# A change to a kernel

A Trainium2 kernel in raw Bass for eight cores. Each change is traced through the code before it is run; then its result is given, and at the end why.

## The inputs

From the reference program:

~~~python
kernel_name = 'mk_prb_d1_jaxref_2048_968005'
def setup_inputs(seed: int = 0):
    np.random.seed(seed)
    _w = jnp.asarray
    def _L0_attn_setup():
        import jax, jax.numpy as jnp
        import numpy as np
        HIDDEN = 2048
        INTER = 4096
        KCONV = 4096
        DT_RANK = 128
        SSM_N = 16
        B_SZ, SEQ = (2, 4096)
        key = jax.random.key(seed)
        ks = jax.random.split(key, 8)
        s = 0.02
        return {'hidden_states': jax.random.normal(ks[0], (B_SZ, SEQ, HIDDEN), jnp.float32), 'W_in': jax.random.normal(ks[1], (2 * INTER, HIDDEN), jnp.float32) * s, 'conv_w': jax.random.normal(ks[2], (INTER, KCONV), jnp.float32) * s, 'W_x': jax.random.normal(ks[3], (DT_RANK + 2 * SSM_N, INTER), jnp.float32) * s, 'W_dt': jax.random.normal(ks[4], (INTER, DT_RANK), jnp.float32) * s, 'b_dt': jax.random.normal(ks[5], (INTER,), jnp.float32) * s, 'D': jnp.ones((INTER,), jnp.float32), 'W_out': jax.random.normal(ks[6], (HIDDEN, INTER), jnp.float32) * s}
    _L0_attn_in = _L0_attn_setup()
    def _L0_ffn_setup():
        import jax, jax.numpy as jnp
        import numpy as np
        B, P = (32, 256)
        DIMS = [2048, 4096, 4096, 2048]
        key = jax.random.key(seed)
        ks = jax.random.split(key, 7)
        def lin(k, fan_out, fan_in):
            s = 1.0 / np.sqrt(fan_in)
            return jax.random.uniform(k, (fan_out, fan_in), jnp.float32, -s, s)
        return {'classifier_input': jax.random.normal(ks[0], (B, P, DIMS[0]), jnp.float32), 'W1': lin(ks[1], DIMS[1], DIMS[0]), 'b1': jax.random.uniform(ks[2], (DIMS[1],), jnp.float32, -0.02, 0.02), 'W2': lin(ks[3], DIMS[2], DIMS[1]), 'b2': jax.random.uniform(ks[4], (DIMS[2],), jnp.float32, -0.02, 0.02), 'W3': lin(ks[5], DIMS[3], DIMS[2]), 'b3': jax.random.uniform(ks[6], (DIMS[3],), jnp.float32, -0.02, 0.02)}
    _L0_ffn_in = _L0_ffn_setup()
    _d = {
        "L0_attn_hidden_states": _L0_attn_in["hidden_states"],
        "L0_attn_W_in": _L0_attn_in["W_in"],
        "L0_attn_conv_w": _L0_attn_in["conv_w"],
        "L0_attn_W_x": _L0_attn_in["W_x"],
        "L0_attn_W_dt": _L0_attn_in["W_dt"],
        "L0_attn_b_dt": _L0_attn_in["b_dt"],
        "L0_attn_D": _L0_attn_in["D"],
        "L0_attn_W_out": _L0_attn_in["W_out"],
        "L0_ffn_W1": _L0_ffn_in["W1"],
        "L0_ffn_b1": _L0_ffn_in["b1"],
        "L0_ffn_W2": _L0_ffn_in["W2"],
        "L0_ffn_b2": _L0_ffn_in["b2"],
        "L0_ffn_W3": _L0_ffn_in["W3"],
        "L0_ffn_b3": _L0_ffn_in["b3"],
    }
    _x0 = _d["L0_attn_hidden_states"]
    _d["L0_attn_hidden_states"] = jax.random.normal(jax.random.fold_in(jax.random.key(seed), 1), (1, 8192, 2048), dtype=_x0.dtype)
    del _x0
    return _d
~~~

## The kernel

This version passes the check below. Parts that the changes do not touch are left out, as marked.

~~~python
import numpy as np
import ml_dtypes
from contextlib import ExitStack
import concourse.bass as bass
import concourse.mybir as mybir
from concourse.bass_utils import run_bass_kernel_spmd
F32 = mybir.dt.float32
F16 = mybir.dt.float16
BF16 = mybir.dt.bfloat16
AF = mybir.ActivationFunctionType
ALU = mybir.AluOpType
HID = 2048
INTER = 4096
SEQ = 8192
N_CORES = 8
TC = SEQ // N_CORES
NT = TC // 128
TH = 512
NPAIR = 16
WNAME = ["WX", "WZ", "W1", "WC", "W2", "WO", "W3"]
KTILES = [8, 8, 8, 16, 16, 16, 16]
PAIRS = [16, 16, 16, 16, 16, 8, 8]
BASE = [0, 16, 32, 48, 64, 80, 88]
KIND = ["copy", "silu", "relu", "gate", "relu", "out", "out"]
DST = ["X1S", "ZS", "H1S", "GS", "H2S"]
SRC = {3: "X1S", 4: "H1S", 5: "GS", 6: "H2S"}
NG = sum(PAIRS)
L = NG - 1
G16 = BASE[3]
GO = BASE[5]
BLK = {"11": 0, "22": 1, "12": 2, "21": 3}
XSUM = {1: ("11", "22", ALU.add), 3: ("12", "22", ALU.subtract), 4: ("21", "11", ALU.subtract),
        6: ("12", "11", ALU.add), 7: ("21", "22", ALU.add)}
WSUM = {5: (0, 1, ALU.add), 2: (2, 3, ALU.add), 1: (0, 3, ALU.add),
        6: (2, 0, ALU.subtract), 7: (1, 3, ALU.subtract)}
LAND = {"22": 5, "11": 2, "12": 6, "21": 7}
SLOT = {3: {5: 4, 2: 5, 1: 0, 6: 6, 7: 3, 3: 1, 4: 2}}
for _s in (4, 5, 6):
    _c = SLOT[_s - 1]
    SLOT[_s] = {5: _c[5], 2: _c[2], 1: _c[1], 6: _c[3], 7: _c[4], 3: _c[6], 4: _c[7]}
TR_ORDER = [(j, q) for j in range(NT) for q in ((0, 1) if j < 4 else (1, 0))]
TR_NO = {jq: i + 1 for i, jq in enumerate(TR_ORDER)}
TR_BANK = {(0, 0): 0, (0, 1): 1, (1, 0): 2, (1, 1): 3, (2, 0): 4, (2, 1): 5, (3, 0): 6, (3, 1): 7,
# ... lines 44 to 51 stand in the diff
    return sum(g >= b for b in BASE) - 1
def raw_base(g):
    return (g % 6) * 4096
def raw_sem(g):
    return 2 * (g % 6)
def raw_val(g):
    return 16 * (g // 6 + 1)
def done(g):
    return g - 1
Q0, Q1, QL = 2, G16 // 2 - 1, NG // 2 - 1
QFIRST = [b // 2 for b in BASE[3:]]
INNER = (5, 2, 1)
DEEP = (5, 2, 1)
A_OF = {1: ("A", 0), 2: ("A", 1), 3: ("S", 3), 4: ("A", 3), 5: ("S", 0), 6: ("S", 1), 7: ("S", 2)}
B_OF = {1: ("B", 0, 0), 2: ("B", 1, 0), 3: ("B", 1, 1), 4: ("T", 3), 5: ("T", 0), 6: ("T", 1), 7: ("T", 2)}
IN_ORDER = {1: 1, 3: 2, 2: 3, 4: 4}
HOME = {5: (0, 3), 2: (1, 4), 1: (2, 5)}
SCRATCH = {5: 6, 1: 6, 2: 7}
def nested(m, q):
    if q <= Q1:
        return q >= Q0
    since = q - max(f for f in QFIRST if f <= q)
# ... lines 74 to 90 left out
WSLOT = {}
for _q in range(G16 // 2, QL + 1):
# ... lines 93 to 95 left out
    else:
        if _q == G16 // 2 + 1:
            _new = dict(zip([(_a, 0), (_a, 1), (_b, 0), (_b, 1)], range(8, 12)))
        else:
            _new = {(_a, 0): WSLOT[(_b - 4, 2)], (_a, 1): WSLOT[(_a - 4, 0)],
                    (_b, 0): WSLOT[(_b - 4, 0)], (_b, 1): WSLOT[(_b - 4, 1)]}
        _new.update({(_a, 2): WSLOT[(_a - 2, 3)], (_a, 3): WSLOT[(_b - 2, 3)],
                     (_b, 2): WSLOT[(_a - 2, 2)], (_b, 3): WSLOT[(_a - 2, 1)]})
    WSLOT.update(_new)
WLOAD = {}
_n = [G16 // 6] * 12
for _q in range(G16 // 2, QL + 1):
    for _i in (0, 1, 2, 3):
        for _g in (2 * _q, 2 * _q + 1):
            _n[WSLOT[(_g, _i)]] += 1
            WLOAD[(_g, _i)] = _n[WSLOT[(_g, _i)]]
# ... lines 112 to 122 left out
UNO = {u: n for n, u in enumerate(USES)}
def first(n):
    q, m, i = USES[n]
    return q - max(f for f in QFIRST if f <= q) == (1 if m == 1 else 2)
# ... lines 127 to 133 left out
def first_use(m, i, q):
    return UNO[(max(f for f in QFIRST if f <= q) + (1 if m == 1 else 2), m, i)]
# ... lines 136 to 156 left out
def build_program():
    nc = bass.Bass("TRN2", target_bir_lowering=False)
    dram = {}
    def din(name, shape, dt):
        dram[name] = nc.dram_tensor(name, shape, dt, kind="ExternalInput")
    din("X", [TC, HID], F32)
    din("XT", [HID, TC], F32)
    for w, nk, np_ in zip(WNAME, KTILES, PAIRS):
        din(w, [128, np_ * 4 * nk * 128], F16)
    din("CONST", [128, 113], F32)
    din("IDH", [128, 128], BF16)
    dram["OUT"] = nc.dram_tensor("OUT", [HID, TC], F32, kind="ExternalOutput")
    dram["TS"] = nc.dram_tensor("TS", [128, 9 * 2048], BF16, kind="Internal")
    for name in DST:
        dram[name] = nc.dram_tensor(name, [128, 4 * 16 * TH], BF16, kind="Internal")
    with ExitStack() as ctx:
        def sb(name, cols, dt):
            return ctx.enter_context(nc.sbuf_tensor(name, [128, cols], dt))
        def sem(name):
            return ctx.enter_context(nc.semaphore(name))
        sF = sb("sF", 7 * 8192, BF16)
        sW = sb("sW", 9 * 4096, F16)
        sM = sb("sM", 5120, F32)
        sST = sb("sST", NT * 32, F32)
        sCN = sb("sCN", 113, F32)
        sID = sb("sID", 128, BF16)
        sP5 = sb("sP5", 512, F32)
# ... lines 184 to 189 stand in the diff
        s_blk = {b: sem(f"blk{b}") for b in BLK}
        s_next = {b: sem(f"next{b}") for b in BLK}
        s_z = [sem(f"z{i}") for i in range(3)]
        s_st = [sem(f"st{i}") for i in range(3)]
        s_xcopy = sem("xcopy")
        s_res = [sem(f"res{u}") for u in range(2)]
        s_ring = [sem(f"ring{i}") for i in range(8)]
        s_end = [sem(f"end{u}") for u in range(2)]
        s_tr, s_std = sem("tr"), sem("std")
        s_m = {m: sem(f"m{m}") for m in (5, 2, 1, 3, 4, 6, 7)}
        s_ia = {m: sem(f"ia{m}") for m in INNER}
        s_ib = {m: sem(f"ib{m}") for m in INNER}
        s_ic = {m: sem(f"ic{m}") for m in INNER}
        s_id = {m: sem(f"id{m}") for m in INNER}
        s_bn, s_mean, s_neg = sem("bn"), sem("mean"), sem("neg")
        s_normd, s_evd = sem("normd"), sem("evd")
        s_w = {m: sem(f"w{m}") for m in (5, 2, 1, 6, 7)}
        s_ws = {m: sem(f"ws{m}") for m in INNER}
        s_xt = {m: sem(f"xt{m}") for m in INNER}
        s_i12 = {m: sem(f"i12_{m}") for m in INNER}
        s_i22 = {m: sem(f"i22_{m}") for m in INNER}
        s_f = {m: sem(f"f{m}") for m in (1, 3, 4, 6, 7)}
        s_d, s_e, s_c22, s_c11 = sem("d"), sem("e"), sem("c22"), sem("c11")
        s_gate = {b: sem(f"gate{b}") for b in BLK}
        s_resadd = sem("resadd")
        s_ln, s_rstd, s_nmr = sem("ln"), sem("rstd"), sem("nmr")
        s_norma, s_eva, s_open = sem("norma"), sem("eva"), sem("open")
        s_s2 = sem("s2")
        s_i11 = {m: sem(f"i11_{m}") for m in INNER}
        s_i21 = {m: sem(f"i21_{m}") for m in INNER}
        s_out = {b: sem(f"out{b}") for b in BLK}
# ... lines 221 to 235 left out
        def xt(j):
            if j < 6:
                return f_f32(4 + j // 2, j % 2)
            return sW[:, (j - 2) * 4096:(j - 1) * 4096].bitcast(F32)
        def xtm(j):
            return sM[:, (j % 4) * 1024:(j % 4 + 1) * 1024].bitcast(BF16)
        def stat(j, a, b):
            return sST[:, j * 32 + a:j * 32 + b]
# ... lines 244 to 254 left out
        def blk(g, i):
            c0 = WSLOT[(g, i)] * 2048
# ... lines 257 to 281 left out
        def ts_at(m, i):
            c0 = (INNER.index(m) * 3 + i - 2) * 2048
            return dram["TS"][:, c0:c0 + 2048]
# ... lines 285 to 304 left out
        def act_rows(name, p):
            return dram[name][:, :].rearrange("p (b k t) -> p b k t", b=4, k=16)[:, :, p, :]
        def out_at(g, b):
            r0 = (int(b[0]) - 1) * 1024 + (g - BASE[layer(g)]) * 128
            c0 = (int(b[1]) - 1) * 512
            return dram["OUT"][r0:r0 + 128, c0:c0 + 512]
        def whole(e, m, g):
            if nested(m, g // 2):
                e.wait_ge((s_ic, s_id)[g % 2][m], nth(m, g // 2))
            else:
                e.wait_ge(s_m[m], plain(m, g))
        def landed(e, s, b):
            if s == 3:
                e.wait_ge(s_blk[b], 16)
            else:
                e.wait_ge(s_next[b], 16 * (s - 3))
        def buffer_free(e, k):
            q, m, i = USES[k]
            e.wait_ge({2: s_ib, 3: s_ic, 4: s_id}[i][m], nth(m, q))
            if stored(k):
                e.wait_ge(s_ts[k % 4], 16 * store_count(k))
            made = [XNO[(q, m, j)] for j in (3, 4) if i == 2 and (q, m, j) in XNO]
            if made:
# ... lines 328 to 333 stand in the diff
                c0 = ((g - BASE[layer(g)]) * 4 + 2 * a) * n
                e.dma_start(sW[:, raw_base(g) + 2 * a * n:raw_base(g) + (2 * a + 2) * n],
                            dram[WNAME[layer(g)]][:, c0:c0 + 2 * n]).then_inc(s_wr[raw_sem(g) + a], 16)
            for j in range(4):
                load_x(j)
            load_w(0, 0)
            load_w(0, 1)
            load_x(4)
            load_x(5)
            load_w(1, 0)
            load_w(1, 1)
            load_x(6)
            load_x(7)
            for g in (2, 3):
                load_w(g, 0)
                load_w(g, 1)
            e.wait_ge(s_norma, NORM_A[6])
            load_w(4, 0)
            load_w(4, 1)
            e.wait_ge(s_normd, NORM_D[(7, 0)])
            load_w(5, 0)
            load_w(5, 1)
# ... lines 356 to 363 left out
            def load_block(g, i):
                c0 = ((g - BASE[layer(g)]) * 4 + i) * 2048
                e.dma_start(blk(g, i), dram[WNAME[layer(g)]][:, c0:c0 + 2048]).then_inc(s_wr[WSLOT[(g, i)]], 16)
            def load_next(s, b):
                o = BLK[b] * 8192
                e.dma_start(block(s, b), dram[SRC[s]][:, o:o + 8192]).then_inc(s_next[b], 16)
# ... lines 370 to 384 left out
            for i0, gs in ((0, (2 * q, 2 * q + 1)), (2, (2 * q, 2 * q + 1)), (0, (2 * q + 2, 2 * q + 3))):
                for g in gs:
                    for i in (i0, i0 + 1):
                        e.wait_ge(s_m[7], done(G16 - 6 + WSLOT[(g, i)] // 2))
                        load_block(g, i)
            for q in range(G16 // 2, QL + 1):
                g0, g1, N, M = 2 * q, 2 * q + 1, q + 1, q + 2
                x1 = nested(1, q)
                xn = N <= QL and nested(5, N)
# ... lines 394 to 397 left out
                if x1 and first(UNO[(q, 1, 2)]):
                    for i in (2, 3, 4):
                        store_sum(UNO[(q, 1, i)])
                if N in QFIRST:
# ... lines 402 to 407 left out
                if x1:
# ... lines 409 to 412 left out
                if N in QFIRST:
                    e.wait_ge(s_m[3], done(g1))
                    load_next(layer(g0) + 1, "12")
                if x1:
                    refill(UNO[(q, 1, 3)])
                if xn and first(UNO[(N, 5, 2)]):
# ... lines 419 to 423 left out
                if N in QFIRST:
                    e.wait_ge(s_m[4], done(g1))
                    load_next(layer(g0) + 1, "21")
                if x1:
                    refill(UNO[(q, 1, 4)])
                new = xn and first(UNO[(N, 5, 2)])
# ... lines 430 to 432 left out
                if new:
                    store_sum(UNO[(N, 2, 2)])
                if xn:
# ... lines 436 to 441 left out
                if xn:
                    if new:
# ... lines 444 to 448 left out
                if xn:
                    if new:
                        store_sum(UNO[(N, 2, 3)])
                    refill(UNO[(N, 5, 4)])
                if M in QFIRST:
# ... lines 454 to 461 left out
                if xn:
                    refill(UNO[(N, 2, 3)])
                    if new:
# ... lines 465 to 475 left out
        def pool_program(e):
# ... lines 477 to 482 left out
            def load_blk(s, b):
                o = BLK[b] * 8192
                e.dma_start(block(s, b), dram[SRC[s]][:, o:o + 8192]).then_inc(s_blk[b], 16)
# ... lines 486 to 488 left out
            x1 = dram["X1S"][:, :].rearrange("p (b k t) -> p b k t", b=4, k=16)
            for s, last, sel in ((2, (1, "21"), slice(0, 4, 3)), (0, (1, "22"), slice(1, 3))):
                e.wait_ge(s_open, STD_NO[last])
                for g in range(2):
                    e.dma_start(x1[:, sel, g, :],
                                stg(s).rearrange("p (b g t) -> p b g t", b=2, g=2)[:, :, g, :]).then_inc(s_st[s], 16)
            for p in range(2, GO):
                if p == G16 - 2:
                    whole(e, 5, G16 - 1)
                    whole(e, 2, G16 - 1)
                    load_blk(3, "12")
                    whole(e, 1, G16 - 1)
                    load_blk(3, "21")
                kind = KIND[layer(p)]
                if kind == "gate":
                    e.wait_ge(s_gate["11"], p - G16 + 1)
                    e.wait_ge(s_gate["22"], p - G16 + 1)
                elif kind == "copy":
                    e.wait_ge(s_c11, done(p))
                    e.wait_ge(s_out["21"], done(p))
                else:
                    e.wait_ge(s_out["11"], p - 15 if p < G16 else p - 31)
# ... lines 511 to 518 stand in the diff
                if G16 <= p + 2 < G16 + NPAIR:
                    if p + 2 == G16:
                        stored(2 * NPAIR - 1)
                    e.wait_ge(s_st[(p - 1) % 3], st_val(p - 1))
                    load_z(p + 2)
            def add(g, b):
                t = tile_no(g, b)
                if b in ("12", "21"):
                    e.wait_ge(s_out[b], done(g) - NPAIR)
                else:
                    e.wait_ge({"22": s_c22, "11": s_c11}[b], done(g))
                if g >= BASE[6]:
                    e.wait_ge(s_ring[t], ring_val(g - PAIRS[5]))
                e.dma_start(out_at(g, b), tile(g, b), accum_op=ALU.add).then_inc(s_ring[t], 16)
            e.wait_ge(s_xcopy, 16 * NT)
            for q in range(GO // 2, QL + 1):
# ... lines 535 to 540 stand in the diff
                if q + 1 in QFIRST or q == QL:
                    if g1 < L:
                        add(g1, "22")
                    add(g0, "11")
                else:
                    add(g0, "11")
                    add(g1, "22")
                if g1 < L:
                    add(g1, "11")
            for g in (L - 1, L):
                for b in ("12", "21", "22", "11"):
                    e.wait_ge(s_ring[tile_no(g, b)], ring_val(g if g < L or b in ("12", "21") else g - 2))
        def tensor_program(e):
            def transposes(j):
                for q in ((0, 1) if j < 4 else (1, 0)):
                    if j in NORM_A:
                        e.wait_ge(s_norma, NORM_A[j])
                    else:
                        e.wait_ge(s_normd, NORM_D[(j, q)])
                    b = TR_BANK[(j, q)]
                    for old in TR_ORDER[:TR_NO[(j, q)] - 1]:
                        if TR_BANK[old] == b and j >= 4 and old[0] >= j - 2:
                            if old in EVD:
# ... lines 564 to 571 left out
            def std(g, blk):
# ... lines 573 to 577 left out
                e.wait_ge(s_wr[raw_sem(g) + i], raw_val(g))
# ... lines 579 to 588 left out
            def product(g, m, bank):
# ... lines 590 to 593 left out
                if m in (3, 4) and s >= 3:
                    i = {3: 0, 4: 3}[m]
                    e.wait_ge(s_wr[WSLOT[(g, i)]], 16 * WLOAD[(g, i)])
                elif m in (3, 4):
                    e.wait_ge(s_wr[raw_sem(g) + m - 3], raw_val(g))
# ... lines 599 to 748 left out
            for q in range(G16 // 2, QL + 1):
                g0, g1, N = 2 * q, 2 * q + 1, q + 1
                last = N in QFIRST or N > QL
# ... lines 752 to 777 left out
                    inner_a(N, 5)
                    product_6(g1)
                    inner_b(N, 5)
                    product_7(g1)
                    inner_a(N, 2)
                    inner_c(N, 5)
                    inner_b(N, 2)
                    product_3(2 * N)
                    inner_d(N, 5)
                    inner_c(N, 2)
                    product_3(2 * N + 1)
                    inner_d(N, 2)
                    product_4(2 * N)
                else:
                    product_5(2 * N)
                    product_6(g1)
                    product_7(g1)
                    product_2(2 * N)
                    product_5(2 * N + 1)
                    product_3(2 * N)
                    product_2(2 * N + 1)
                    product_3(2 * N + 1)
# ... lines 800 to 807 stand in the diff
            def negmean(j):
                e.wait_ge(s_mean, j + 1)
                e.tensor_scalar(stat(j, 29, 30), stat(j, 24, 25), -1.0, None, ALU.mult).then_inc(s_neg, 1)
            def norm(j, lo, n):
                e.wait_ge(s_rstd, j + 1)
                if j >= 4:
                    e.wait_ge(s_tr, TR_NO[(j - 4, 1)])
                e.tensor_scalar(xtm(j)[:, lo:lo + n], xt(j)[:, lo:lo + n], stat(j, 24, 25), stat(j, 27, 28),
                                ALU.subtract, ALU.mult).then_inc(s_normd, 1)
            def evac(j, q):
                e.wait_ge(s_tr, TR_NO[(j, q)])
                dst = XN[f"{q + 1}{j // 4 + 1}"].rearrange("p (k t) -> p k t", k=8)
                src = ps[TR_BANK[(j, q)]][:].bitcast(BF16).rearrange("p (k t) -> p k t", k=8)
                e.tensor_copy(dst[:, :, (j % 4) * 128:(j % 4 + 1) * 128], src).then_inc(s_evd, 1)
            def strip(m, t):
                a, b, op = XSUM[m]
                o, x, y = (v.rearrange("p (k t) -> p k t", k=8)[:, :, t * 128:(t + 1) * 128]
                           for v in (FORM0[m], XN[a], XN[b]))
                e.tensor_tensor(o, x, y, op).then_inc(s_f[m], 1)
            def pieces(s, m, n):
                a, b, op = XSUM[m]
                o, x, y = (form(s, m), XN[a], XN[b]) if s == 0 else (form(s, m), block(s, a), block(s, b))
                w = (4096 if s == 0 else 8192) // n
# ... lines 831 to 833 left out
            def w_sum(g, m):
                a, b, op = WSUM[m]
                if m in (5, 2, 1):
                    e.wait_ge(s_wr[raw_sem(g) + (0 if m == 5 else 1)], raw_val(g))
# ... lines 838 to 845 left out
            def w_loaded(g, i):
                e.wait_ge(s_wr[WSLOT[(g, i)]], 16 * WLOAD[(g, i)])
# ... lines 848 to 851 left out
            def sum_2(g):
                w_loaded(g, 2)
                w_loaded(g, 3)
                e.tensor_tensor(blk(g, 2), blk(g, 2), blk(g, 3), ALU.add).then_inc(s_w[2], 1)
# ... lines 856 to 869 left out
            def sum_7(g):
                used(5, g // 2)
                e.wait_ge(s_w[1], done(g))
                e.tensor_tensor(blk(g, 1), blk(g, 1), blk(g, 0), ALU.subtract).then_inc(s_w[7], 1)
# ... lines 874 to 885 left out
            def inner_sum(q, m, i):
                a11, a12, a21, a22 = (w_quarter(q, m, k) for k in range(4))
                s1, s2, s3, s4 = (w_inner(q, m, j) for j in (5, 6, 7, 3))
                n = nth(m, q)
                k, mm = SUM_USES[SUM_USES.index((q, m)) - 1]
                e.wait_ge({1: s_ia, 2: s_ib, 3: s_ic, 4: s_ic}[i][mm], nth(mm, k))
                e.wait_ge(s_ws[mm], 4 * nth(mm, k))
                e.wait_ge(s_w[m], done(2 * q + 1))
                if i in (2, 4):
                    e.wait_ge(s_ws[m], 4 * n - 4 + i - 1 - (i == 4))
                out, a, b, op = {1: (s1, a21, a22, ALU.add), 2: (s2, s1, a11, ALU.subtract),
                                 3: (s3, a11, a21, ALU.subtract), 4: (s4, a12, s2, ALU.subtract)}[i]
                e.tensor_tensor(out, a, b, op).then_inc(s_ws[m], 1)
            def token_sum(q, m, i):
                s = layer(2 * q)
                b11, b12, b21, b22 = (x_quarter(q, m, k // 2, k % 2) for k in range(4))
                if i == 1:
                    e.wait_ge(s_m[m], plain(m, 2 * q - 1))
                    for k in {5: (1, 3, 7), 2: (1, 4, 6), 1: (1,)}[m]:
                        e.wait_ge(s_f[k], fbase(k, s) + 4)
                    e.tensor_tensor(b12, b12, b11, ALU.subtract).then_inc(s_xt[m], 1)
                    return
                n = UNO[(q, m, i)]
                if not first(n) and not kept(n):
                    return
                if n >= 4:
                    buffer_free(e, n - 4)
                else:
                    for k in (2, 1):
                        e.wait_ge(s_id[k], nth(k, Q1))
                        e.wait_ge(s_ws[k], 4 * nth(k, Q1))
                if i == 2:
                    e.wait_ge(s_xt[m], XNO[USES[first_use(m, 2, q)][:2] + (1,)])
                elif (q, m, 2) in XNO:
                    e.wait_ge(s_xt[m], XNO[(q, m, 2)])
                else:
                    k = UNO[(q, m, 2)]
                    e.wait_ge(s_q[k % 4], 16 * load_count(k))
                out, t2 = x_inner_sum(q, m, i), x_inner_sum(q, m, 2)
                a, b = {2: (b22, b12), 3: (t2, b11), 4: (b21, t2)}[i]
                e.tensor_tensor(out, a, b, ALU.subtract).then_inc(s_xt[m], 1)
# ... lines 927 to 935 left out
            def inner_12(q, m):
                e.wait_ge(s_ib[m], nth(m, q))
                e.wait_ge(s_i11[m], 2 * nth(m, q))
                e.wait_ge({5: s_c22, 2: s_c11, 1: s_e}[m], done(2 * q - 2))
                e.tensor_tensor(ps[HOME[m][0]][:, 256:512], ps[SCRATCH[m]][:, 0:256], p5_buf(m),
                                ALU.add).then_inc(s_i12[m], 1)
            def inner_22(q, m):
                e.wait_ge(s_ic[m], nth(m, q))
                e.wait_ge({5: s_c22, 2: s_c11, 1: s_e}[m], done(2 * q - 1))
                e.tensor_tensor(ps[HOME[m][1]][:, 256:512], ps[SCRATCH[m]][:, 0:256], p5_buf(m),
                                ALU.add).then_inc(s_i22[m], 1)
# ... lines 947 to 955 left out
            def gate(g, b, src):
# ... lines 957 to 959 left out
                e.scalar_tensor_tensor(dst, src, sCN[:, dcol:dcol + 1], dst, ALU.mult, ALU.mult).then_inc(s_gate[b], 1)
# ... lines 961 to 971 left out
            def b3_at(g, b):
                col = 97 + (int(b[0]) - 1) * 8 + g - BASE[6]
                return sCN[:, col:col + 1]
# ... lines 975 to 990 left out
            def close6(g):
                kind = KIND[layer(g)]
                src = ps[banks(g)[0]][:]
                e.wait_ge(s_m[6], done(g))
                e.wait_ge(s_e, done(g))
                if kind == "out":
                    close_out(g, "22", src)
                    return
                if kind == "copy":
                    if g != 4:
                        e.wait_ge(s_st[g % 3], st_val(g - 3))
                    out = stg(g % 3, BLK["22"])
                else:
                    out = fbuf(g % 2)
                    gate_done(g - 2, "22")
                e.tensor_tensor(out, src, e_buf(g % 2), ALU.add).then_inc(s_c22, 1)
                if kind == "gate":
                    e.wait_ge(s_c22, done(g))
                    gate(g, "22", fbuf(g % 2))
            def close7(g):
                kind = KIND[layer(g)]
                src = ps[banks(g)[1]][:]
                e.wait_ge(s_m[7], done(g))
                if kind == "out":
                    close_out(g, "11", src)
                    return
                out = stg(g % 3, BLK["11"]) if kind == "copy" else e_buf(g % 2)
                e.tensor_tensor(out, src, e_buf(g % 2), ALU.add).then_inc(s_c11, 1)
                if kind == "gate":
                    e.wait_ge(s_c11, done(g))
                    gate(g, "11", e_buf(g % 2))
            def gate_12(g):
                if KIND[layer(g)] == "gate":
                    e.wait_ge(s_m[3], done(g))
                    e.wait_ge(s_z[g % 3], 16 * ((g - G16) // 3 + 1))
                    gate(g, "12", ps[banks(g)[0]][:])
            def gate_21(g):
                if KIND[layer(g)] == "gate":
                    e.wait_ge(s_m[4], done(g))
                    gate(g, "21", ps[banks(g)[1]][:])
            def blocks(s, *bs):
# ... lines 1032 to 1048 stand in the diff
            negmean(4)
            stats(5)
            negmean(5)
            stats(6)
            negmean(6)
            evac(4, 0)
            stats(7)
            evac(5, 0)
            norm(7, 1024, 1024)
            norm(7, 0, 1024)
            evac(7, 1)
            evac(7, 0)
            for t in range(4):
                if t == 0:
                    e.wait_ge(s_eva, EVA[(4, 1)])
                    e.wait_ge(s_evd, EVD[(3, 0)])
                if t == 1:
                    e.wait_ge(s_eva, EVA[(5, 1)])
                if t == 2:
                    e.wait_ge(s_eva, EVA[(6, 1)])
                if t == 3:
                    e.wait_ge(s_evd, EVD[(7, 1)])
                strip(1, t)
            w_sum(2, 5)
            w_sum(2, 2)
            w_sum(2, 1)
            for t in range(4):
                if t == 2:
                    e.wait_ge(s_eva, EVA[(6, 0)])
                if t == 3:
                    e.wait_ge(s_evd, EVD[(7, 0)])
                strip(3, t)
# ... lines 1081 to 1087 stand in the diff
            x_inner_sums(1)
            make_d(2)
            w_sum(3, 1)
            make_e(2)
            w_sum(2, 6)
            w_sum(2, 7)
            e.wait_ge(s_std, STD_NO[(1, "22")])
            e.wait_ge(s_f[3], 4)
            pieces(0, 6, 2)
            make_d(3)
            make_e(3)
            e.wait_ge(s_f[4], 2)
            pieces(0, 7, 2)
            w_sum(4, 5)
            w_sum(5, 5)
            w_inner_sums(2, 5)
            close6(2)
            w_sum(3, 6)
            w_sum(4, 2)
            w_sum(5, 2)
            close7(2)
            w_inner_sums(2, 2)
            inner_12(2, 5)
# ... lines 1111 to 1113 left out
            close6(3)
            inner_22(2, 5)
            inner_12(2, 2)
            w_inner_sums(2, 1)
            for q in range(Q0, Q1 + 1):
                g0, g1 = 2 * q, 2 * q + 1
                make_d(g0)
                close7(g0 - 1)
                inner_22(q, 2)
# ... lines 1123 to 1126 left out
                inner_12(q, 1)
# ... lines 1128 to 1130 left out
                inner_22(q, 1)
# ... lines 1132 to 1139 left out
                close6(g0)
                if q < Q1:
                    w_inner_sums(q + 1, 2)
                else:
                    sum_2(G16)
                w_sum(g1, 7)
                close7(g0)
                if q < Q1:
                    inner_12(q + 1, 5)
                    w_sum(g0 + 2, 1)
                    w_sum(g1 + 2, 1)
                    close6(g1)
                    inner_22(q + 1, 5)
                    inner_12(q + 1, 2)
# ... lines 1154 to 1187 left out
            sum_2(G16 + 1)
            close6(G16 - 1)
            close7(G16 - 1)
            form_3(3)
            first_sums(G16 // 2)
            for q in range(G16 // 2, QL + 1):
                g0, g1, N = 2 * q, 2 * q + 1, q + 1
                n0, n1 = 2 * N, 2 * N + 1
                s = layer(g0)
                x1 = nested(1, q)
                if q in QFIRST:
# ... lines 1199 to 1202 left out
                    sum_7(g0)
                    gate_21(g1)
                    form_7(s)
                    sum_5(n0)
                    make_e(g1)
                    close6(g0)
                    sum_6(g1)
                    close7(g0)
                    sum_7(g1)
                    sum_5(n1)
                    sum_2(n0)
                    close6(g1)
                    sum_2(n1)
                    close7(g1)
                    if nested(1, N):
                        for i in (1, 2, 3, 4):
                            token_sum(N, 1, i)
                    make_d(n0)
                    sum_1(n0)
                    gate_12(n0)
                    make_d(n1)
                    sum_1(n1)
                    if nested(1, N):
                        inner_sum(N, 1, 1)
                    gate_12(n1)
                elif N in QFIRST or N > QL:
                    if x1:
                        inner_sum(q, 1, 2)
                        sum_6(g0)
                        inner_sum(q, 1, 3)
                        inner_sum(q, 1, 4)
                        token_sum(q, 1, 3)
# ... lines 1235 to 1238 left out
                    if x1:
                        inner_12(q, 1)
                    sum_7(g0)
                    gate_21(g1)
                    if x1:
                        token_sum(q, 1, 4)
                        inner_22(q, 1)
                    sum_7(g1)
                    make_e(g0)
                    close6(g0)
                    if N <= QL:
                        sum_5(n0)
# ... lines 1251 to 1254 left out
                    close6(g1)
                    if N <= QL:
                        sum_5(n1)
                        sum_2(n0)
                    close7(g0)
                    close7(g1)
                    if N <= QL:
                        sum_2(n1)
                        form_3(s + 1)
                        first_sums(N)
                else:
                    xn = nested(5, N)
                    new = xn and first(UNO[(N, 5, 2)])
                    if x1:
                        inner_sum(q, 1, 2)
                        sum_6(g0)
                        inner_sum(q, 1, 3)
                        inner_sum(q, 1, 4)
                    else:
                        sum_6(g0)
                    if x1 and not first(UNO[(q, 1, 2)]):
                        token_sum(q, 1, 3)
                    if x1 and new:
                        inner_12(q, 1)
                    sum_7(g0)
                    gate_21(g0)
                    if x1 and not new:
                        inner_12(q, 1)
                    sum_5(n0)
                    if new:
                        token_sum(N, 5, 1)
                    elif x1 and not first(UNO[(q, 1, 2)]):
# ... lines 1287 to 1300 stand in the diff
                    sum_6(g1)
                    if xn:
                        inner_sum(N, 5, 3)
# ... lines 1304 to 1332 stand in the diff
                        inner_22(N, 2)
                    make_d(n0)
                    if nested(1, N) and not first(UNO[(N, 1, 2)]):
                        token_sum(N, 1, 2)
                    sum_1(n1)
                    if nested(1, N):
                        inner_sum(N, 1, 1)
                    make_d(n1)
                    gate_12(n1)
        def scalar_program(e):
            def rstd(j):
                e.wait_ge(s_mean, j + 1)
                e.activation(stat(j, 26, 27), stat(j, 25, 26), AF.Ln, bias=sCN[:, 96:97],
                             scale=1.0).then_inc(s_ln, 1)
                e.wait_ge(s_ln, j + 1)
                e.activation(stat(j, 27, 28), stat(j, 26, 27), AF.Exp, bias=0.0, scale=-0.5).then_inc(s_rstd, 1)
            def norm(j):
                n = NORM_A[j]
                e.wait_ge(s_rstd, j + 1)
                e.wait_ge(s_neg, n)
                e.activation(stat(j, 28, 29), stat(j, 29, 30), AF.Copy, bias=0.0,
                             scale=stat(j, 27, 28)).then_inc(s_nmr, 1)
                e.wait_ge(s_nmr, n)
                if j >= 4:
                    e.wait_ge(s_tr, TR_NO[(j - 4, 1)])
                e.activation(xtm(j), xt(j), AF.Identity, bias=stat(j, 28, 29),
                             scale=stat(j, 27, 28)).then_inc(s_norma, 1)
            def evac(j, q):
# ... lines 1361 to 1363 left out
                e.activation(dst[:, :, (j % 4) * 128:(j % 4 + 1) * 128], src, AF.Copy, bias=0.0,
                             scale=1.0).then_inc(s_eva, 1)
            def std_out(g, blk, i, q):
# ... lines 1367 to 1369 left out
                e.activation(stg(i, q), ps[2 * g + int(blk[0]) - 1][:], AF.Copy, bias=0.0,
                             scale=1.0).then_inc(s_open, 1)
            def inner_11(q, m):
                e.wait_ge(s_ia[m], nth(m, q))
                e.wait_ge({5: s_c22, 2: s_c11, 1: s_e}[m], done(2 * q - 2))
                e.activation(ps[HOME[m][0]][:, 0:256], ps[SCRATCH[m]][:, 0:256], AF.Copy, bias=0.0,
                             scale=1.0).then_inc(s_i11[m], 1)
                if q > Q0:
                    e.wait_ge(s_i22[m], nth(m, q) - 1)
                e.activation(p5_buf(m), ps[SCRATCH[m]][:, 256:512], AF.Copy, bias=0.0,
                             scale=1.0).then_inc(s_i11[m], 1)
            def inner_21(q, m):
                e.wait_ge(s_i22[m], nth(m, q))
                e.activation(ps[HOME[m][1]][:, 0:256], ps[SCRATCH[m]][:, 0:256], AF.Copy, bias=0.0,
                             scale=1.0).then_inc(s_i21[m], 1)
            def snap(g):
# ... lines 1386 to 1394 left out
                e.activation(e_buf(g % 2), ps[HOME[m][g % 2]][:], AF.Copy, bias=0.0, scale=1.0).then_inc(s_s2, 1)
            def out(g, b, src):
# ... lines 1397 to 1399 left out
                if kind == "copy" or layer(g) == 5:
                    t = e.activation(dst, src, AF.Copy, bias=0.0, scale=1.0)
                elif kind == "silu":
                    t = e.activation(dst, src, AF.Silu, bias=0.0, scale=1.0)
                elif kind == "out":
                    col = 97 + half * 8 + g - BASE[6]
                    t = e.activation(dst, src, AF.Identity, bias=sCN[:, col:col + 1], scale=1.0)
                else:
                    col = (0 if layer(g) == 2 else 32) + half * 16 + g - BASE[layer(g)]
                    t = e.activation(dst, src, AF.Relu, bias=sCN[:, col:col + 1], scale=1.0)
# ... lines 1410 to 1416 left out
                    e.wait_ge(s_out["22"], GO - 1 - 31)
                elif g != 4:
                    e.wait_ge(s_st[g % 3], st_val(g - 3))
            def out_22(g):
                if KIND[layer(g)] in ("silu", "relu"):
                    e.wait_ge(s_c22, done(g))
                    out(g, "22", fbuf(g % 2))
            def out_11(g):
                if KIND[layer(g)] in ("silu", "relu"):
                    e.wait_ge(s_c11, done(g))
                    out(g, "11", e_buf(g % 2))
            def out_12(g):
                if KIND[layer(g)] != "gate":
                    e.wait_ge(s_m[3], done(g))
                    free(g, "12")
                    out(g, "12", ps[banks(g)[0]][:])
            def out_21(g):
                if KIND[layer(g)] != "gate":
                    e.wait_ge(s_m[4], done(g))
                    if g >= GO:
                        free(g, "21")
                    out(g, "21", ps[banks(g)[1]][:])
# ... lines 1439 to 1445 stand in the diff
            norm(2)
            rstd(3)
            evac(1, 1)
            evac(2, 0)
            evac(2, 1)
            rstd(4)
            norm(4)
            rstd(5)
            std_out(0, "11", 2, 0)
            norm(5)
            evac(4, 1)
            rstd(6)
            std_out(0, "21", 2, 2)
            norm(6)
            evac(5, 1)
            rstd(7)
            std_out(1, "11", 2, 1)
            evac(6, 1)
            evac(6, 0)
            std_out(1, "21", 2, 3)
            std_out(0, "12", 0, 2)
            std_out(0, "22", 0, 0)
# ... lines 1468 to 1471 left out
            for q in range(1, Q1 + 1):
# ... lines 1473 to 1493 left out
                if g1 % 4 == 3 and g1 < 4 * NT:
                    rows = slice((g1 // 4) * 256, (g1 // 4 + 1) * 256)
                    e.dma_start(dram["OUT"][rows, :], dram["XT"][rows, :]).then_inc(s_xcopy, 16)
# ... lines 1497 to 1504 left out
            for q in range(G16 // 2, QL + 1):
                g0, g1, N = 2 * q, 2 * q + 1, q + 1
                n0, n1 = 2 * N, 2 * N + 1
                last = N in QFIRST or N > QL
                x1 = nested(1, q)
                xn = N <= QL and nested(5, N)
                out_21(g0)
                if x1:
                    inner_11(q, 1)
                out_21(g1)
                if x1:
# ... lines 1516 to 1520 left out
                if xn:
                    inner_11(N, 5)
                elif not last:
                    snap(n0)
# ... lines 1525 to 1527 left out
                if xn:
                    inner_11(N, 2)
                    snap(n0)
                    inner_21(N, 5)
                    out_12(n0)
                    snap(n1)
                    inner_21(N, 2)
                    out_12(n1)
                elif N <= QL:
                    if last:
                        snap(n0)
                    snap(n1)
                    out_12(n0)
                    out_12(n1)
# ... lines 1542 to 1563 left out
def kernel(**inputs):
    X = np.asarray(inputs["L0_attn_hidden_states"], np.float32).reshape(SEQ, HID)
# ... lines 1566 to 1592 left out
    for c in range(N_CORES):
        xc = np.ascontiguousarray(X[c * TC:(c + 1) * TC])
        in_maps.append({"X": xc, "XT": np.ascontiguousarray(xc.T), **shared})
# ... lines 1596 to 1598 left out
~~~

## The check

Each version is built for the chip and then run in the instruction-level simulator with its race detector on. The run must end, and the outputs must be finite and agree with the reference within bounds. A version can fail by a data race, a semaphore race, a deadlock, NaN or inf, wrong values, a read of memory that it has not written, or a refusal by the build. The simulator fills memory that was never written with NaN and refuses most reads of bytes that still belong to an earlier tile.

## Change 1, to the kernel above

~~~diff
--- before.py
+++ after.py
@@ -44,8 +44,8 @@
            (4, 1): 4, (4, 0): 5, (5, 1): 6, (5, 0): 7, (6, 1): 4, (6, 0): 5, (7, 1): 6, (7, 0): 7}
 EVD = {jq: i + 1 for i, jq in enumerate([(0, 0), (0, 1), (1, 0), (3, 0), (3, 1), (4, 0), (5, 0), (7, 1), (7, 0)])}
 EVA = {jq: i + 1 for i, jq in enumerate([(1, 1), (2, 0), (2, 1), (4, 1), (5, 1), (6, 1), (6, 0)])}
-NORM_A = {1: 1, 2: 2, 4: 3, 5: 4, 6: 5}
-NORM_D = {(0, 0): 1, (0, 1): 1, (3, 0): 2, (3, 1): 3, (7, 1): 4, (7, 0): 5}
+NORM_A = {0: 1, 1: 2, 2: 3, 4: 4, 5: 5, 6: 6}
+NORM_D = {(3, 0): 1, (3, 1): 2, (7, 1): 3, (7, 0): 4}
 STD_NO = {k: i + 1 for i, k in enumerate(
     [(0, "11"), (0, "21"), (1, "11"), (1, "21"), (0, "12"), (0, "22"), (1, "12"), (1, "22")])}
 def layer(g):
@@ -184,6 +184,7 @@
         ps = [ctx.enter_context(nc.psum_tensor(f"ps{b}", [128, 512], F32)) for b in range(8)]
         s_const, s_ident = sem("const"), sem("ident")
         s_x = [sem(f"x{j}") for j in range(NT)]
+        s_xleft = [sem(f"xleft{j}") for j in range(4)]
         s_wr = [sem(f"wr{i}") for i in range(12)]
         s_q = [sem(f"q{i}") for i in range(4)]
         s_ts = [sem(f"ts{i}") for i in range(4)]
@@ -328,6 +329,11 @@
                 e.wait_ge(s_xt[m], max(made))
         def sync_program(e):
             def load_x(j):
+                if j < 4:
+                    rows = dram["X"][j * 128:(j + 1) * 128, :]
+                    e.dma_start(xt(j)[:, 0:1024], rows[:, 0:1024]).then_inc(s_xleft[j], 16)
+                    e.dma_start(xt(j)[:, 1024:2048], rows[:, 1024:2048]).then_inc(s_x[j], 16)
+                    return
                 e.dma_start(xt(j), dram["X"][j * 128:(j + 1) * 128, :]).then_inc(s_x[j], 16)
             def load_w(g, a):
                 n = KTILES[layer(g)] * 128
@@ -511,8 +517,8 @@
                     e.wait_ge(s_out["22"], p - 15 if p < G16 else p - 31)
                 store_pair(p)
                 if p == 2 * NPAIR + 7:
-                    e.wait_ge(s_norma, 4)
-                    e.wait_ge(s_normd, 3)
+                    e.wait_ge(s_norma, NORM_A[5])
+                    e.wait_ge(s_normd, NORM_D[(3, 1)])
                     stored(NPAIR - 1)
                     for b in ("22", "11"):
                         load_blk(3, b)
@@ -535,6 +541,9 @@
                 g0, g1 = 2 * q, 2 * q + 1
                 add(g0, "12")
                 add(g1, "12")
+                if q + 1 == QFIRST[3]:
+                    g, i = g1 + 2, 3
+                    e.wait_ge(s_wr[WSLOT[(g, i)]], 16 * WLOAD[(g, i)])
                 add(g0, "21")
                 add(g1, "21")
                 add(g0, "22")
@@ -800,8 +809,13 @@
                     product_4(2 * N)
         def vector_program(e):
             def stats(j):
-                e.wait_ge(s_x[j], 16)
+                if j < 4:
+                    e.wait_ge(s_xleft[j], 16)
+                else:
+                    e.wait_ge(s_x[j], 16)
                 for q in range(4):
+                    if q == 2 and j < 4:
+                        e.wait_ge(s_x[j], 16)
                     e.bn_stats(stat(j, q * 6, q * 6 + 6), xt(j)[:, q * 512:(q + 1) * 512]).then_inc(s_bn, 1)
                 e.wait_ge(s_bn, 4 * j + 4)
                 e.bn_aggr(stat(j, 24, 26), stat(j, 0, 24)).then_inc(s_mean, 1)
@@ -1032,17 +1046,17 @@
                 for b in bs:
                     landed(e, s, b)
             stats(0)
+            negmean(0)
             stats(1)
             negmean(1)
-            norm(0, 0, 2048)
             stats(2)
             negmean(2)
             stats(3)
             evac(0, 0)
+            norm(3, 0, 1024)
+            norm(3, 1024, 1024)
             evac(0, 1)
             evac(1, 0)
-            norm(3, 0, 1024)
-            norm(3, 1024, 1024)
             evac(3, 0)
             evac(3, 1)
             stats(4)
@@ -1081,7 +1095,7 @@
             pieces(0, 4, 2)
             w_sum(3, 5)
             w_sum(3, 2)
-            e.wait_ge(s_norma, 4)
+            e.wait_ge(s_norma, NORM_A[5])
             x_inner_sums(5)
             x_inner_sums(2)
             e.wait_ge(s_f[1], 4)
@@ -1287,14 +1301,13 @@
                         token_sum(q, 1, 4)
                     gate_21(g1)
                     sum_5(n1)
-                    if new:
-                        token_sum(N, 5, 2)
+                    if x1 and new:
+                        inner_22(q, 1)
                     if xn:
                         inner_sum(N, 5, 1)
-                        if not new:
-                            token_sum(N, 5, 2)
+                        token_sum(N, 5, 2)
                         inner_sum(N, 5, 2)
-                    if x1:
+                    if x1 and not new:
                         inner_22(q, 1)
                     make_e(g0)
                     close6(g0)
@@ -1304,29 +1317,47 @@
                         inner_sum(N, 5, 4)
                     close7(g0)
                     make_e(g1)
-                    if xn:
+                    if new:
+                        sum_7(g1)
+                        sum_2(n0)
+                        sum_2(n1)
+                        token_sum(N, 2, 1)
+                        inner_sum(N, 2, 1)
+                        inner_12(N, 5)
                         token_sum(N, 5, 3)
-                    sum_7(g1)
-                    sum_2(n0)
-                    if new:
-                        token_sum(N, 2, 1)
-                    close6(g1)
-                    if xn:
-                        inner_12(N, 5)
-                    sum_2(n1)
-                    if xn:
-                        inner_sum(N, 2, 1)
-                    close7(g1)
-                    if xn:
+                        close6(g1)
                         token_sum(N, 2, 2)
+                        inner_sum(N, 2, 2)
+                        close7(g1)
                         token_sum(N, 5, 4)
-                        inner_sum(N, 2, 2)
                         inner_22(N, 5)
                         inner_sum(N, 2, 3)
                         inner_sum(N, 2, 4)
                         token_sum(N, 2, 3)
                         inner_12(N, 2)
                         token_sum(N, 2, 4)
+                    else:
+                        if xn:
+                            token_sum(N, 5, 3)
+                        sum_7(g1)
+                        sum_2(n0)
+                        close6(g1)
+                        if xn:
+                            inner_12(N, 5)
+                        sum_2(n1)
+                        if xn:
+                            inner_sum(N, 2, 1)
+                        close7(g1)
+                        if xn:
+                            token_sum(N, 2, 2)
+                            token_sum(N, 5, 4)
+                            inner_sum(N, 2, 2)
+                            inner_22(N, 5)
+                            inner_sum(N, 2, 3)
+                            inner_sum(N, 2, 4)
+                            token_sum(N, 2, 3)
+                            inner_12(N, 2)
+                            token_sum(N, 2, 4)
                     sum_1(n0)
                     gate_12(n0)
                     if xn:
@@ -1439,7 +1470,9 @@
             e.dma_start(sCN[:], dram["CONST"][:]).then_inc(s_const, 16)
             e.dma_start(sID[:], dram["IDH"][:]).then_inc(s_ident, 16)
             e.wait_ge(s_const, 16)
+            e.activation(stat(0, 30, 31), sCN[:, 96:97], AF.Ln, bias=sCN[:, 96:97], scale=1.0)
             rstd(0)
+            norm(0)
             rstd(1)
             norm(1)
             rstd(2)
~~~

### Trace

1. Hunks in order.
- NORM_A and NORM_D are renumbered: tile 0's normalisation moves from `s_normd` to `s_norma`.
- `s_xleft[0..3]` are new semaphores.
- `load_x(j<4)` becomes two half-row DMAs into `xt(j)`.
- The pool literals 4 and 3 become `NORM_A[5]` and `NORM_D[(3, 1)]`.
- The pool add loop gains a wait on `s_wr[WSLOT[(g1+2, 3)]]`.
- `stats` waits per half.
- The vector prologue drops `norm(0,…)`, gains `negmean(0)`, and moves `norm(3)` up.
- A literal 4 on vector becomes `NORM_A[5]`.
- `inner_22(q,1)` and `token_sum(N,5,2)` swap around; the tail of an ordinary iteration splits into `new` and not `new`.
- Scalar gains a dummy Ln into `stat(0,30,31)`, and `norm(0)`.

2. Renumbering. Scalar runs `norm` in the order 0, 1, 2, 4, 5, 6, so `s_norma` reaches 1 to 6, as the table says. `norm(j)` also waits `s_neg` and `s_nmr` at that number. Vector's `negmean` order is 0, 1, 2, 4, 5, 6, and `s_nmr` rises once per norm. Vector norms are (3, low), (3, high), (7, high), (7, low), giving 1, 2, 3, 4, which matches NORM_D. `transposes(0)` takes the `j in NORM_A` branch and waits 1. Old `s_norma` 4 meant tile 5, now `NORM_A[5]` = 5; old `s_normd` 3 meant (3,1), now 2. Both replacements keep their meaning. Whether a left-out line holds a literal cannot be seen.

3. Split load. Two DMAs write columns 0:1024 and 1024:2048, each with its own semaphore reaching 16, so no shared count can be met early. `stats(0)`: pieces q=0 and 1 read columns 0:1024 after `s_xleft`; q=2 is preceded by `s_x[j]`, 16. `bn_aggr` waits `s_bn` 4j+4, and four increments per tile still occur. Scalar's `norm(0)` reads all of `xt(0)` behind `s_rstd`, which follows `s_mean`, which follows both halves. Ordered for tiles 0 to 3.

4. Does tile 0's new reader leave a reuse of `xt(0)` unordered? Vector used to read it itself; scalar now does. The first strip on vector waits `s_eva` at `EVA[(4, 1)]`. Scalar's `evac(4,1)` follows `norm(5)` and `norm(0)` on a strict FIFO engine, and transposes of tile 0 wait `s_norma` too. `x_inner_sums(5)` comes after `NORM_A[5]`, and pool's `load_blk(3,…)` after `NORM_A[5]` and `NORM_D[(3,1)]`. For `xtm(0)`, its next writer is scalar `norm(4)`, which waits `s_tr` for (0,1). No gap remains in the printed lines.

5. Prologue order as a possible cycle. Vector reaches `evac(0,0)`, waiting transpose 1, which needs `s_norma` 1; scalar supplies it after `rstd(0)` and `negmean(0)`, both fed by vector work before the evac. Then `norm(3)` waits `s_rstd` 4. Scalar reaches `rstd(3)` after `norm(2)`, needing only `s_neg` 3 and means 1 to 4, all earlier on vector. EVD order stays (0,0), (0,1), (1,0), (3,0), (3,1).

6. Dummy Ln. It reads `sCN` column 96 after `s_const`, and writes column 30 of tile 0's 32. The columns used through the other `stat` slices are 0:24, 24:26, 26, 27, 28, 29. No printed `stat` slice reads 30. The operands have the form `rstd` already gives the engine. The same column is the Ln bias in `rstd`, presumably a positive epsilon, so the result is finite.

7. Pool wait. QFIRST is [24, 32, 40, 44], so it fires at q = 43: g0 = 86, g1 = 87, block (89,3). Slot: `(_b, 3): WSLOT[(_a - 2, 1)]`, that of (86,1), last used by product 7 of 86 through `sum_7`. Held back are adds 21, 22 and 11 of 86 and 87. Who needs them? Under the two-tile rotation implied by `s_ring`'s eight tiles, outputs of 88 and 89 do. Scalar's `out_12(88)` and `out_12(89)` need only the "12" adds, already issued. `out_21(88)` needs the held add, yet waits product 4 of 88. On tensor, `product_4(2 * N)` comes after `product_2(2 * N + 1)`, which needs vector `sum_2(89)`, which itself waits block (89,3). So the load already precedes `out_21(88)`. Closes of 86 and 87 need tiles of 84 and 85, added at q = 42. No cycle appears. The wait is a `>=` on a count whose next load overwrites the block only after its use, so a later increment cannot fake it.

8. `inner_22(q,1)` earlier when `new`. It waits `s_ic[1]` and `s_e` for 2q-1, and now runs before `inner_sum(N,5,1)` and `token_sum(N,5,2)`. Could tensor's inner_c(q,1) need those two? They feed inner_a and inner_b of (N,5), which use scratch bank 6, the same as product 1 (`SCRATCH = {5: 6, 1: 6, 2: 7}`), so they must follow inner_c(q,1). The exact tensor lines are left out. `token_sum(N,5,2)` still precedes `inner_sum(N,5,2)` and the first `inner_12(N,5)`.

9. The `new` tail against tensor's printed order: inner_a 5, product_6(g1), inner_b 5, product_7(g1), inner_a 2, inner_c 5, inner_b 2, product_3, inner_d 5, inner_c 2.
- `inner_sum(N,2,1)` waits `s_ia[5]` and `s_w[2]` for n1; `sum_2(n1)` now sits before it.
- `inner_12(N,5)` waits `s_ib[5]`, needing product_6(g1), whose `sum_6(g1)` is earlier.
- `token_sum(N,5,3)` then feeds inner_c 5; inner_a 2 ahead of it has `token_sum(N,2,1)` and `inner_sum(N,2,1)`.
- `inner_sum(N,2,2)` needs `s_ib[5]`, before product_7; `close7(g1)` needs product_7, whose `sum_7(g1)` is first in the tail.
- `token_sum(N,5,4)` precedes `inner_22(N,5)`, which needs inner_c 5; inner_d 5 comes later.
Tensor and vector do not cross.

10. Counts. Within each m the order of token sums, inner sums, `sum_2` and `sum_7` is unchanged, so the per-m `s_xt`, `s_ws` and `s_w` numbers hold. Buffer reuse is still guarded: `token_sum(N,5,3)` takes the buffer of (q,1,2) and `token_sum(N,2,2)` that of (q,1,3), through `buffer_free`.

11. The sync queue. `sum_2(n1)` now stands before `token_sum(N,5,3)`, and waits blocks (n1,2) and (n1,3). These take the slots of (g0,2) and (g0,1), free after products 6 and 7 of g0. If sync stored (N,5,3) before issuing (n1,3), vector and sync would wait on each other. The lines with those stores and loads are left out. The relative order of token sums 5/3, 2/2, 5/4, 2/3, 2/4 is unchanged, so stores follow production as before. The printed part does not show such a cycle.

12. The not `new` branch repeats the old sequence with the `new` items removed: `token_sum(N,5,3)`, `sum_7`, `sum_2(n0)`, `close6`, `inner_12`, and so on, an identical order. Its `inner_22(q,1)` keeps its old place.

13. Weighing. Handshakes are consistently renumbered, moved reads stay covered, and both new waits trace to earlier producers. The riskiest new access is scalar's read of `xt(0)`, closed by `NORM_A[5]`. The residual doubt is a deadlock between sync's stores and `sum_2(n1)`, resting on unseen lines. The forecast is a pass.

Verdict before the run: it passes the check (chance of passing: 75 in 100).

### Result

The version passed the check.

## Why change 1 passed

A near version failed with a semaphore race:

~~~text
SemaphoreRace: DVE (I-13883) waits for semaphore $102 x0 >= 16, which can be met by SP (I-46) (incremented it to 16) and also by SP (I-47) (incremented it to 32): on hardware the wait may pass after either.
~~~

From that version to this one:

~~~diff
--- before.py
+++ after.py
@@ -185,4 +185,5 @@
         s_const, s_ident = sem("const"), sem("ident")
         s_x = [sem(f"x{j}") for j in range(NT)]
+        s_xleft = [sem(f"xleft{j}") for j in range(4)]
         s_wr = [sem(f"wr{i}") for i in range(12)]
         s_q = [sem(f"q{i}") for i in range(4)]
@@ -330,7 +331,7 @@
             def load_x(j):
                 if j < 4:
-                    for c in (0, 1024):
-                        e.dma_start(xt(j)[:, c:c + 1024],
-                                    dram["X"][j * 128:(j + 1) * 128, c:c + 1024]).then_inc(s_x[j], 16)
+                    rows = dram["X"][j * 128:(j + 1) * 128, :]
+                    e.dma_start(xt(j)[:, 0:1024], rows[:, 0:1024]).then_inc(s_xleft[j], 16)
+                    e.dma_start(xt(j)[:, 1024:2048], rows[:, 1024:2048]).then_inc(s_x[j], 16)
                     return
                 e.dma_start(xt(j), dram["X"][j * 128:(j + 1) * 128, :]).then_inc(s_x[j], 16)
@@ -809,8 +810,11 @@
         def vector_program(e):
             def stats(j):
-                e.wait_ge(s_x[j], 16)
+                if j < 4:
+                    e.wait_ge(s_xleft[j], 16)
+                else:
+                    e.wait_ge(s_x[j], 16)
                 for q in range(4):
                     if q == 2 and j < 4:
-                        e.wait_ge(s_x[j], 32)
+                        e.wait_ge(s_x[j], 16)
                     e.bn_stats(stat(j, q * 6, q * 6 + 6), xt(j)[:, q * 512:(q + 1) * 512]).then_inc(s_bn, 1)
                 e.wait_ge(s_bn, 4 * j + 4)
~~~

The weakest place is the split of tiles 0 to 3 into two half-row DMAs in `load_x`. `stats` reads columns 0:1024 early, so its first wait must mean that the left half has landed. Here it does: the left DMA alone increments `s_xleft[j]`, the right one alone `s_x[j]`, and each wait is for the full 16 of one DMA. `if q == 2 and j < 4` places the second wait before the first right-half `bn_stats`.

The near version put both DMAs on `s_x[j]`, then waited for 16 and later 32. Its message says that a DVE wait for 16 "can be met by SP (I-46)" and "also by SP (I-47)": the two halves of one tile. The message gives ids and no names for the instructions, but the lines that differ change only those halves' semaphores and their waits, and the version with them passes.

The deciding rule is on the Trainium skill's DMA page: each participating engine adds its own +1, two DMAs in flight sharing a semaphore can fill a count between them, and an intermediate count does not say which bytes have landed. So 16 could mix both halves; 32 was sound. Before the change one DMA per tile made 16 unambiguous.

Scalar's `norm(0)` reads both halves behind `s_rstd`, hence `s_mean`, after both waits. The simulator's pass settles nothing about the chip.

The trace in hindsight. The forecast was right. Step 3 decided it: "each with its own semaphore reaching 16, so no shared count can be met early" is exactly what the near version lacked.

Some steps rested on unprinted lines. Step 8 assumed the tensor order around inner_c of (q,1). Step 10 named buffer predecessors although most of `USES` is left out. Step 11 could not see the sync stores and loads. Step 7 took its product order from the printed lists, while the tensor lines just after `last = N in QFIRST or N > QL` are left out; q = 43 is such a last trip. The run ending without deadlock settles the doubts of steps 7, 8 and 11 for the simulator, and the clean detector with the right outputs shows that no hidden stale literal, step 2's doubt, does harm there.

To carry over. When one load is split into several DMAs so that a reader can start on the first part, check that the early wait counts a semaphore which only that part's DMA increments, or that every other increment of it is ordered before the wait or before that part's DMA and counted in the threshold, or is ordered after the wait or after that part's increments; a partial threshold on one shared by DMAs with no such order does not identify the part.
